# A change to a kernel

A Trainium2 kernel in raw Bass. Each change is traced through the code before it is run; then its result is given, and at the end why.

## The inputs

From the reference program:

~~~python
kernel_name = 'mk_xattn_seq_d4_seqx_r4_14c2b4'
~~~

The reference program's inputs, by name, type and shape:

~~~text
x: float32 [8, 256, 512]
ctx_2048: float32 [8, 256, 512]
mask_BxS2_ik0: int32 [8, 256]
L0_xattn_ln1_w: float32 [512]
L0_xattn_ln1_b: float32 [512]
L0_xattn_ln2_w: float32 [512]
L0_xattn_ln2_b: float32 [512]
L0_xattn_maa_x: float32 [512]
L0_xattn_maa_w1: float32 [512, 160]
L0_xattn_maa_w2: float32 [5, 32, 512]
L0_xattn_maa_stack: float32 [1, 5, 512]
L0_xattn_time_decay: float32 [512]
L0_xattn_td_w1: float32 [512, 64]
L0_xattn_td_w2: float32 [64, 512]
L0_xattn_u: float32 [32, 16, 1]
L0_xattn_Wr: float32 [512, 512]
L0_xattn_Wk: float32 [512, 512]
L0_xattn_Wv: float32 [512, 512]
L0_xattn_Wg: float32 [512, 512]
L0_xattn_Wo: float32 [512, 512]
L0_xattn_gn_w: float32 [512]
L0_xattn_gn_b: float32 [512]
L0_xattn_ffn_maa_k: float32 [512]
L0_xattn_ffn_maa_r: float32 [512]
L0_xattn_Wfk: float32 [512, 512]
L0_xattn_Wfr: float32 [512, 512]
L0_xattn_Wfv: float32 [512, 512]
L1_xattn_q_w: float32 [512, 512]
L1_xattn_q_b: float32 [512]
L1_xattn_kv_w: float32 [512, 1024]
L1_xattn_kv_b: float32 [1024]
L1_xattn_out_w: float32 [512, 512]
L1_xattn_out_b: float32 [512]
L1_xattn_postnorm_w: float32 [512]
L1_xattn_mlp_w1: float32 [512, 2048]
L1_xattn_mlp_b1: float32 [2048]
L1_xattn_mlp_w2: float32 [2048, 512]
L1_xattn_mlp_b2: float32 [512]
L2_xattn_ln1_w: float32 [512]
L2_xattn_ln1_b: float32 [512]
L2_xattn_ln2_w: float32 [512]
L2_xattn_ln2_b: float32 [512]
L2_xattn_maa_x: float32 [512]
L2_xattn_maa_w1: float32 [512, 160]
L2_xattn_maa_w2: float32 [5, 32, 512]
L2_xattn_maa_stack: float32 [5, 512]
L2_xattn_time_decay: float32 [512]
L2_xattn_decay_w1: float32 [512, 64]
L2_xattn_decay_w2: float32 [64, 512]
L2_xattn_faaaa: float32 [32, 16]
L2_xattn_Wr: float32 [512, 512]
L2_xattn_Wk: float32 [512, 512]
L2_xattn_Wv: float32 [512, 512]
L2_xattn_Wg: float32 [512, 512]
L2_xattn_Wo: float32 [512, 512]
L2_xattn_gn_w: float32 [512]
L2_xattn_gn_b: float32 [512]
L2_xattn_ffn_maa_k: float32 [512]
L2_xattn_ffn_maa_r: float32 [512]
L2_xattn_ffn_Wk: float32 [512, 512]
L2_xattn_ffn_Wr: float32 [512, 512]
L2_xattn_ffn_Wv: float32 [512, 512]
L3_xattn_w_q: float32 [512, 512]
L3_xattn_w_k: float32 [512, 512]
L3_xattn_w_v: float32 [512, 512]
L3_xattn_w_o: float32 [512, 512]
L3_xattn_alpha: float32 []
~~~

## The kernel

This version passes the check below. Parts that the changes do not touch are left out, as marked.

~~~python
import numpy as np
from contextlib import ExitStack
import concourse.bass as bass
from concourse import mybir
F32 = mybir.dt.float32
F32R = mybir.dt.float32r
I32 = mybir.dt.int32
ALU = mybir.AluOpType
ACT = mybir.ActivationFunctionType
AX = mybir.AxisListType.X
P = 128
E = 512
NC = E // P
B = 8
T = 256
TT = T // P
S = 16
HT = P // S
DM = 32
DD = 64
NG = 16
EPS = 1e-5
(LN1W, LN1B, MAAX, MAAK, MAAW, MAAV, MAAR, MAAG, DECAY, BONUS,
 GNW, GNB, LN2W, LN2B, FMK, FMR) = range(16)
NPAR = 16
(A_XK, C_OT, A_XW, A_PK, A_XR, A_PD1, C_GNT, A_XG, A_PD2, A_PR, C_WO, A_XV, A_PG, C_XT, A_PV,
 C_FR, A_CF, C_FK, F_XT, A_VT, C_FV, F_W1) = range(22)
NJ = 22
IN_C = (C_OT, C_GNT, C_WO, C_XT, C_FR, C_FK, C_FV)
IN_F = (F_XT, F_W1)
# ... lines 31 to 37 stand in the diff
    return n * per + k
def wait(eng, sem, value):
    if not (isinstance(value, int) and value <= 0):
        eng.wait_ge(sem, value)
def wait_apart(eng, s, sem, value):
    eng.wait_ge(sem, value)
    eng.nop().then_inc(s["parted"], 1)
def in_step(t, j):
    return 0 <= (t - 1 if j in IN_C else t + 2 if j in IN_F else t + 1) < B
class Step:
    def __init__(self, layer, t, u=None):
        tt = t if u is None else u * 2 + t
        self.first_t, self.t, self.parity = t, tt, t % 2
        self.wkv, self.behind = 0 <= t < B, in_step(t, C_OT)
        self.ahead, self.first = in_step(t, A_XK), in_step(t, F_XT)
        self.nb, self.nc = tt + B * layer, tt + (B * layer - 1)
        self.na, self.nf = tt + (B * layer + 1), tt + (B * layer + 2)
# ... lines 55 to 59 left out
    def job(self, j):
        return self.jobs + sum(in_step(self.first_t, i) for i in range(j + 1))
    def fills_before(self, j):
        return self.fills[j % 2] + sum(in_step(self.first_t, i) for i in range(j % 2, j, 2))
    def read(self, j):
        return self.fills_before(j) + 1
def pipeline(eng, layer, body):
    for t in (-2, -1, 0):
        body(Step(layer, t))
    with eng.Fori(0, 2) as u:
        body(Step(layer, 1, u))
# ... lines 71 to 78 stand in the diff
            return ctx.enter_context(nc.sbuf_tensor(tag + name, shape, dt))
        wr, wk, wv, wg, wo = (sb(n, [P, NC, E]) for n in ("wr", "wk", "wv", "wg", "wo"))
        wfk, wfr, wfv = (sb(n, [P, NC, E]) for n in ("wfk", "wfr", "wfv"))
        w1 = sb("w1", [P, NC, 5 * DM])
        w2 = sb("w2", [P, E])
        w2g = sb("w2g", [P, E])
        td1 = sb("td1", [P, NC, DD])
        td2 = sb("td2", [P, E])
        par = sb("par", [P, NPAR, NC])
# ... lines 88 to 100 stand in the diff
        c0, c1, xr = (sb(n, [P, 1024]) for n in ("c0", "c1", "xr"))
        ext2 = sb("ext2", [P, NC, T + 1])
        th = sb("th", [P, 4, T])
        thg = sb("thg", [P, T])
        td = sb("td", [P, T])
        small = sb("small", [P, 384])
        norms = {w: (small[:, o:o + 12].rearrange("p (a b) -> p a b", a=2),
                     small[:, o + 16:o + 20].rearrange("p (a b) -> p a b", a=2),
                     small[:, o + 24:o + 26], small[:, o + 28:o + 30]) for w, o in (("1", 0), ("2", 32))}
        hsum = small[:, 64:128]
        hvar = small[:, 128:192]
        hve = small[:, 192:256]
        hrs = small[:, 256:320]
        coef = small[:, 320:384]
        nhalf = k["nhalf"]
        def cm(x):
# ... lines 117 to 124 stand in the diff
        def step_end(eng, st):
            eng.nop().then_inc(s["step_done"], 1)
            wait_apart(eng, s, s["step_done"], up_to(st.steps, 5, 5))
        def job_of(st, j):
            return D[j % 2], dcm[j % 2]
        with nc.Block() as block:
            @block.sync
            def _(sp):
                def load(sem, *pairs):
                    for dst, name in pairs:
                        sp.dma_start(dst[:, :, :], w[name].rearrange("(c p) n -> p c n", p=P)).then_inc(s[sem], 16)
                sp.dma_start(par[:, :, :], w["par"]).then_inc(s["weights"], 16)
                load("weights", (w1, "w1"))
                def load_ahead():
                    sp.dma_start(w2[:, :], w["w2"][0:P, :]).then_inc(s["weights_a"], 16)
                    sp.wait_ge(s["zeros"], up_to(layer, 7, 2))
                    sp.dma_start(w2g[0:DM, :], w["w2"][P:P + DM, :]).then_inc(s["weights_a"], 16)
                    sp.dma_start(td2[0:DD, :], w["td2"]).then_inc(s["weights_a"], 16)
# ... lines 143 to 159 stand in the diff
                        sp.dma_start(xd[st.t - 1], tm(xr)).then_inc(s["x_stored"], 16)
                        sp.wait_ge(s["x_stored"], up_to(st.nc, 16, 16))
                    step_end(sp, st)
                pipeline(sp, layer, body)
            @block.tensor
            def _(pe):
                pe.wait_ge(s["weights"], up_to(layer, 16 * 2, 16 * 2))
                pe.wait_ge(s["zeros"], up_to(layer, 7, 7))
                def free(st, j):
                    wait(pe, s[f"free{j % 2}"], st.fills_before(j))
# ... lines 170 to 192 left out
                def dense(st, j):
# ... lines 194 to 203 left out
                    elif j == C_XT:
                        pe.wait_ge(s["normed2"], up_to(st.nc, 2, 2))
                        m = transposes_cm(dc, tm(c1))
                    elif j == C_FR:
                        pe.wait_ge(s["mix2"], up_to(st.nc, 8, 4))
                        m = product_tm(dt_, wfr, cm(c1))
                    elif j == C_FK:
                        pe.wait_ge(s["mix2"], up_to(st.nc, 8, 8))
                        m = product_cm(dc, wfk, cm(c1))
                    elif j == C_FV:
                        pe.wait_ge(s["kk"], up_to(st.nc, 1, 1))
# ... lines 215 to 218 left out
                    elif j == F_W1:
                        pe.wait_ge(s["mix0"], up_to(st.nf, 4, 4))
# ... lines 221 to 225 left out
                    elif j in MIXES:
                        f = MIXES[j][0]
                        pe.wait_ge(s["tanh1"], up_to(st.na, 5, 5))
# ... lines 229 to 232 left out
                    elif j in (A_PK, A_PV, A_PR, A_PG):
                        turn, wt = {A_PK: (0, wk), A_PR: (2, wr), A_PG: (3, wg), A_PV: (4, wv)}[j]
                        pe.wait_ge(s["mixed"], up_to(st.na, 5, turn + 1))
                        m = product_cm(dc, wt, cm((m0, m1)[turn % 2]))
                    elif j == A_PD1:
                        pe.wait_ge(s["mixed"], up_to(st.na, 5, 2))
                        for c in range(NC):
                            m = pe.matmul(dt_[0:DD, 0, 0:T], td1[:, c, :], cm(m1)[:, c, :], start=(c == 0), stop=(c == NC - 1))
                    elif j == A_PD2:
                        pe.wait_ge(s["tanh_d"], up_to(st.na, 1, 1))
                        for o in range(NC):
                            m = pe.matmul(dc[:, o, :], td2[:, o * P:(o + 1) * P], td[:, :], start=True, stop=True)
                    elif j == A_CF:
                        pe.wait_ge(s["ruk"], up_to(st.na, 4, 4))
                        for tt in range(TT):
                            for c in range(NC):
                                m = pe.matmul(dt_[:, 0, (tt * NC + c) * HT:(tt * NC + c + 1) * HT],
                                              cm(a0)[:, c, tt * P:(tt + 1) * P], head8[:, :], start=True, stop=True)
                    elif j == A_VT:
# ... lines 252 to 277 stand in the diff
                    if st.first_t == -1:
# ... lines 279 to 289 stand in the diff
                        if st.wkv and g >= 1:
                            reduce_heads(st, g - 1)
                    if st.wkv:
                        reduce_heads(st, NG - 1)
                        pe.wait_ge(s["reduced"], up_to(st.nb, NG, NG))
                    pe.wait_ge(s["dense"], st.job(NJ - 1))
                    step_end(pe, st)
                pipeline(pe, layer, body)
            @block.scalar
            def _(act):
                act.wait_ge(s["weights"], up_to(layer, 16 * 2, 16 * 2))
                act.wait_ge(s["zeros"], up_to(layer, 7, 7))
                def dense(st, j):
                    dt_, dc = job_of(st, j)
                    q = st.parity
                    def made():
                        act.wait_ge(s["dense"], st.job(j))
                    fr = s[f"free{j % 2}"]
# ... lines 308 to 311 left out
                    elif j == C_GNT:
# ... lines 313 to 316 left out
                        m.then_inc(fr, 1)
                    elif j in (C_XT, F_XT):
                        dst, lw, lb, row, batch = ((ext2, LN2W, LN2B, 0, st.t - 1) if j == C_XT
# ... lines 320 to 326 left out
                        m.then_inc(fr, 1)
                    elif j == C_FR:
                        made()
                        act.wait_ge(s["mix2"], up_to(st.nc, 8, 8))
                        act.activation(tm(c0), dt_[:, :, :], ACT.Tanh, scale=0.5).then_inc(fr, 1)
                    elif j == C_FK:
                        made()
                        act.activation(cm(c1), dc, ACT.Relu).then_inc(fr, 1)
                        act.wait_ge(fr, st.read(j))
                        act.activation(c1[:, :], c1[:, :], ACT.Square).then_inc(s["kk"], 1)
                    elif j == F_W1:
                        made()
                        for f in range(4):
                            act.activation(th[f * DM:(f + 1) * DM, f, :], dt_[f * DM:(f + 1) * DM, 0, 0:T],
                                           ACT.Tanh).then_inc(s["tanh1"], 1)
                        act.activation(thg[0:DM, :], dt_[0:DM, 0, T:2 * T], ACT.Tanh).then_inc(s["tanh1"], 1)
                        act.wait_ge(s["tanh1"], up_to(st.nf, 5, 5))
                        act.nop().then_inc(fr, 1)
                    elif j == A_PK:
                        made()
                        act.activation(kT[1 - q][:, :, :], dc, ACT.Copy).then_inc(fr, 1)
                    elif j == A_PR:
                        made()
                        act.activation(rT[1 - q][:, :, :], dc, ACT.Copy).then_inc(fr, 1)
                    elif j == A_PD1:
                        made()
                        act.activation(td[0:DD, :], dt_[0:DD, 0, 0:T], ACT.Tanh).then_inc(s["tanh_d"], 1)
                        act.wait_ge(s["tanh_d"], up_to(st.na, 1, 1))
                        act.nop().then_inc(fr, 1)
                    elif j == A_PD2:
                        made()
                        for c in range(NC):
                            m = act.activation(cm(a0)[:, c, :], dc[:, c, :], ACT.Exp, bias=par[:, DECAY, c:c + 1])
                        m.then_inc(fr, 1)
                        act.wait_ge(fr, st.read(j))
                        act.activation(decay[1 - q][:, :, 1:T + 1], cm(a0), ACT.Exp, scale=-1.0).then_inc(s["decay"], 1)
                    elif j == A_PV:
                        made()
# ... lines 365 to 371 stand in the diff
                        act.activation(cm(a0), dc, ACT.Tanh, scale=0.5).then_inc(s["g_tanh"], 1)
                def wkv(st, g):
                    c, jg = g // 4, g % 4
# ... lines 375 to 392 stand in the diff
                            wkv(st, g)
                            if g % 4 == 1 and g >= 4:
                                read_o(st, g // 4 - 1)
                        for j in SLOTS[g]:
                            if in_step(st.first_t, j):
                                dense(st, j)
                    if st.wkv:
                        read_o(st, NC - 1)
                        act.wait_ge(s["o_read"], up_to(st.nb, NC, NC))
# ... lines 402 to 408 stand in the diff
                pipeline(act, layer, body)
            @block.gpsimd
            def _(pool):
                pool.memset(w2g[:, :], 0.0).then_inc(s["zeros"], 1)
                pool.memset(td2[:, :], 0.0).then_inc(s["zeros"], 1)
                pool.memset(th[:, :, :], 0.0).then_inc(s["zeros"], 1)
                pool.memset(thg[:, :], 0.0).then_inc(s["zeros"], 1)
                pool.memset(td[:, :], 0.0).then_inc(s["zeros"], 1)
                pool.memset(decay[0][:, :, 0:1], 0.0).then_inc(s["zeros"], 1)
                pool.memset(decay[1][:, :, 0:1], 0.0).then_inc(s["zeros"], 1)
                def inverse_root(ssem, var, tmp, out, n, scale):
                    pool.tensor_scalar(tmp, var, scale, EPS, ALU.mult, ALU.add).then_inc(ssem, 1)
                    pool.wait_ge(ssem, up_to(n, 2, 1))
                    pool.tensor_tensor(out, tmp, nhalf[:, :], ALU.pow).then_inc(ssem, 1)
                def dense(st, j):
                    q = st.parity
                    if j == C_WO:
                        _, mv, vare, rstd = norms["2"]
                        wait_apart(pool, s, s["moments2"], up_to(st.nc, 2, 2))
                        inverse_root(s["rstd2"], mv[:, :, 1], vare, rstd, st.nc, 1.0)
                    elif j in MIXES:
                        turn = MIXES[j][1]
# ... lines 431 to 456 stand in the diff
                            inverse_root(s["rstd1"], mv[:, :, 1], vare, rstd, st.nf, 1.0)
                        for j in SLOTS[g]:
                            if in_step(st.first_t, j):
# ... lines 460 to 469 stand in the diff
                    if st.first:
                        pool.wait_ge(s["rstd1"], up_to(st.nf, 2, 2))
                    step_end(pool, st)
                pipeline(pool, layer, body)
            @block.vector
            def _(dve):
                dve.wait_ge(s["weights"], up_to(layer, 16 * 2, 16 * 2))
# ... lines 477 to 483 left out
                def normalise(x, out, n, which):
# ... lines 485 to 487 left out
                    for tt in range(TT):
                        dve.tensor_scalar(out[:, tt, :], x[:, tt, :], mv[:, tt, 0:1], rstd[:, tt:tt + 1],
                                          ALU.subtract, ALU.mult).then_inc(s["normed" + which], 1)
                def inverse_root(sem, n, x, half, y):
# ... lines 492 to 502 left out
                def shift(src, out, sem):
                    dve.tensor_tensor(cm(out), src[:, :, 0:T], src[:, :, 1:T + 1], ALU.subtract).then_inc(sem, 1)
                def mix(out, shifted, src, coef_row, sem):
                    for c in range(NC):
                        dve.scalar_tensor_tensor(out=cm(out)[:, c, :], in0=cm(shifted)[:, c, :],
                                                 scalar=par[:, coef_row, c:c + 1], in1=src[:, c, 1:T + 1],
                                                 op0=ALU.mult, op1=ALU.add).then_inc(sem, 1)
                def dense(st, j):
                    dt_, dc = job_of(st, j)
                    q = st.parity
                    def made():
                        dve.wait_ge(s["dense"], st.job(j))
                    def read(j):
                        dve.wait_ge(s[f"free{j % 2}"], st.read(j))
                    fr = s[f"free{j % 2}"]
                    if j == C_OT:
# ... lines 519 to 524 left out
                        m.then_inc(fr, 1)
# ... lines 526 to 533 left out
                    elif j == C_GNT:
                        read(j)
                        dve.scalar_tensor_tensor(out=cm(c0), in0=cm(c0), scalar=0.5, in1=gT[1 - q][:, :, :],
                                                 op0=ALU.mult, op1=ALU.mult).then_inc(s["gated"], 1)
                    elif j == C_WO:
                        made()
                        dve.wait_ge(s["x_residual"], up_to(st.nc, 16, 16))
                        dve.tensor_tensor(tm(xr), tm(xr), dt_[:, :, :], ALU.add).then_inc(fr, 1)
# ... lines 542 to 544 left out
                    elif j == C_XT:
                        read(j)
                        shift(ext2, c0, s["shifted2"])
                        dve.wait_ge(s["shifted2"], up_to(st.nc, 1, 1))
# ... lines 549 to 552 left out
                    elif j == C_FV:
                        made()
                        read(C_FR)
                        dve.scalar_tensor_tensor(out=tm(c0), in0=tm(c0), scalar=1.0, in1=dt_[:, :, :],
                                                 op0=ALU.add, op1=ALU.mult).then_inc(fr, 1)
                        read(j)
                        dve.scalar_tensor_tensor(out=xr[:, :], in0=c0[:, :], scalar=0.5, in1=xr[:, :],
                                                 op0=ALU.mult, op1=ALU.add).then_inc(s["x_new"], 1)
                    elif j == F_XT:
                        read(j)
                        shift(ext, sx, s["shifted1"])
                        dve.wait_ge(s["shifted1"], up_to(st.nf, 1, 1))
                        mix(m0, sx, ext, MAAX, s["mix0"])
                    elif j in MIXES:
                        f, turn, last = MIXES[j]
                        made()
                        if turn >= 2:
                            dve.wait_ge(s["dense"], st.job(last))
                        for c in range(NC):
                            m = dve.scalar_tensor_tensor(out=cm((m0, m1)[turn % 2])[:, c, :], in0=dc[:, c, :],
                                                         scalar=par[:, MAAK + f, c:c + 1], in1=cm(sx)[:, c, :],
                                                         op0=ALU.add, op1=ALU.mult).then_inc(s["shift_mixed"], 1)
                        dve.wait_ge(s["shift_mixed"], up_to(st.na, 20, 4 * turn + 4))
                        dve.nop().then_inc(fr, 1)
                    elif j == A_PG:
                        dve.wait_ge(s["g_tanh"], up_to(st.na, 1, 1))
                        dve.scalar_tensor_tensor(out=gT[1 - q][:, :, :], in0=cm(a0), scalar=1.0, in1=dc,
                                                 op0=ALU.add, op1=ALU.mult).then_inc(fr, 1)
                        read(j)
                        read(A_PR)
                        read(A_PK)
                        for c in range(NC):
                            dve.scalar_tensor_tensor(out=cm(a0)[:, c, :], in0=rT[1 - q][:, c, :],
                                                     scalar=par[:, BONUS, c:c + 1], in1=kT[1 - q][:, c, :],
                                                     op0=ALU.mult, op1=ALU.mult).then_inc(s["ruk"], 1)
                    elif j == A_CF:
                        made()
                        dve.tensor_copy(coef, dt_[:, 0, 0:TT * NC * HT]).then_inc(fr, 1)
# ... lines 591 to 623 stand in the diff
                            wkv(st, g)
                        if st.behind and g == 1:
                            dve.wait_ge(s["squared"], up_to(st.nc, 1, 1))
                            dve.tensor_reduce(hvar, oP[:, :, :].rearrange("p c (h j) -> p (c h) j", j=S), AX, ALU.add)\
                               .then_inc(s["hvar"], 1)
                            dve.wait_ge(s["hvar"], up_to(st.nc, 1, 1))
                            dve.tensor_scalar(hve, hvar, 1.0 / S, EPS, ALU.mult, ALU.add).then_inc(s["hve"], 1)
                            dve.wait_ge(s["hve"], up_to(st.nc, 1, 1))
                            inverse_root(s["hrs"], st.nc, hve, hvar, hrs)
                        if st.first and C_FK in SLOTS[g]:
                            dve.wait_ge(s["x_loaded"], up_to(st.nf, 16, 16))
                            moments(tm(a0), st.nf, "1")
                        for j in SLOTS[g]:
                            if in_step(st.first_t, j):
                                dense(st, j)
                        if st.first and F_XT in SLOTS[(g + 1) % NG]:
                            if st.ahead:
# ... lines 641 to 647 stand in the diff
                        dve.wait_ge(s["mix0"], up_to(st.nf, 4, 4))
                    if st.behind:
# ... lines 650 to 660 stand in the diff
KT = KEYS // P
F = 2048
NF = F // P
RMS_EPS = 1e-6
MASKED = -3e38
QB, KB, VB, PW, B1 = 0, NC, 2 * NC, 3 * NC, 4 * NC
L_Q, L_KX, L_VX, L_P = 0, 1, 2, 3
# ... lines 668 to 677 left out
    before = sum(i % 2 in buffers for i in L_NEXT) if not isinstance(n, int) or n >= 0 else 0
# ... lines 679 to 681 left out
def latent_layer(nc, k, s, w, ctx_dram, mask, x_src, x_dst):
    ident, nhalf = k["ident"], k["nhalf"]
    with ExitStack() as ctx:
        def sb(name, shape, dt=F32):
            return ctx.enter_context(nc.sbuf_tensor("l_" + name, shape, dt))
# ... lines 687 to 700 left out
        kT = sb("kT", [P, NC, KEYS])
        v = sb("v", [P, KT, E])
        probs = [[sb(f"probs{i}{j}", [P, KEYS]) for j in range(TT)] for i in range(2)]
        ring = sb("ring", [P, 8, KT, T])
# ... lines 705 to 711 left out
        D, V, O = k["D"], k["V"], k["O"]
# ... lines 713 to 721 left out
        xs = x_src.rearrange("b (s p) e -> b p s e", p=P)
# ... lines 723 to 735 left out
        with nc.Block() as block:
            @block.sync
            def _(sp):
# ... lines 739 to 750 left out
                def batch(n):
# ... lines 752 to 769 left out
            def _(pe):
                pe.wait_ge(s["l_weights"], 16 * 6)
                pe.wait_ge(s["l_zeros"], 2)
                def batch(n):
                    def free(j):
# ... lines 775 to 903 left out
            def _(act):
                act.wait_ge(s["l_weights"], 16 * 6)
                def batch(n):
# ... lines 907 to 986 left out
            def _(pool):
# ... lines 988 to 990 left out
                def batch(n, first):
# ... lines 992 to 1012 left out
            def _(dve):
                dve.wait_ge(s["l_weights"], 16 * 6)
                dve.wait_ge(s["l_zeros"], 2)
                def batch(n):
# ... lines 1017 to 1086 left out
        self.n, self.parity = (n if u is None else u * 2 + n), n % 2
# ... lines 1088 to 1101 left out
def cross_layer(nc, k, s, w, ctx_dram, x_src, out):
    ident = k["ident"]
    scale = float(E) ** -0.5
    with ExitStack() as ctx:
        def sb(name, shape, dt=F32):
            return ctx.enter_context(nc.sbuf_tensor("x_" + name, shape, dt))
# ... lines 1108 to 1114 left out
        cT, xT, kT = pair("cT", [P, NC, T]), pair("xT", [P, NC, T]), pair("kT", [P, NC, T])
# ... lines 1116 to 1120 left out
        D, S_, PT_ = k["D"], k["V"], k["O"]
        dcm = [d[:, :, :].rearrange("p b (c t) -> p (b c) t", t=T) for d in D]
        cs = ctx_dram.rearrange("b (s p) e -> b p s e", p=P)
        xs = x_src.rearrange("b (s p) e -> b p s e", p=P)
# ... lines 1125 to 1135 left out
        with nc.Block() as block:
            @block.sync
            def _(sp):
# ... lines 1139 to 1142 left out
                def batch(b):
# ... lines 1144 to 1157 left out
            def _(pe):
# ... lines 1159 to 1171 left out
                def batch(b):
                    def free(j):
# ... lines 1174 to 1233 left out
            def _(act):
                for i, dst in enumerate((wkq, wvo)):
                    for half in range(2):
                        act.wait_ge(s["x_dense"], 2 * i + half + 1)
                        act.activation(dst[:, 2 * half:2 * half + 2, :], D[half][:, :, :], ACT.Copy)\
                           .then_inc(s[f"x_free{half}"], 1)
                def batch(b):
                    def copy(j, dst):
                        i = b.buffer(j)
                        act.wait_ge(s["x_dense"], b.made(j))
                        act.activation(dst[:, :, :], dcm[i], ACT.Copy).then_inc(s[f"x_free{i}"], 1)
# ... lines 1245 to 1251 left out
                    if b.this:
                        act.wait_ge(s["x_dense"], b.made(X_PT))
                        for kt in range(TT):
                            act.activation(pT[:, kt, :], PT_[kt][:, 0:T], ACT.Copy).then_inc(s["x_pt_read"], 1)
# ... lines 1256 to 1261 left out
            def _(dve):
                dve.wait_ge(s["x_weights_v"], 16 * 3)
                def batch(b):
                    def made(j):
                        dve.wait_ge(s["x_dense"], b.made(j))
                    if b.this:
# ... lines 1268 to 1271 left out
                        dve.tensor_scalar(neg, top, -scale, None, ALU.mult).then_inc(s["x_neg"], 1)
                    if b.more:
                        made(X_CT)
                        dve.tensor_copy(cT[1 - b.parity][:, :, :], dcm[0]).then_inc(s["x_free0"], 1)
                    if b.this:
# ... lines 1277 to 1279 left out
                        dve.tensor_scalar(gain, inv, alpha[:, 0:1], None, ALU.mult).then_inc(s["x_gain"], 1)
# ... lines 1281 to 1283 left out
                        for tt in range(TT):
                            dve.scalar_tensor_tensor(out=y[b.parity][:, tt, :], in0=D[1][:, tt, :],
                                                     scalar=gain[:, tt:tt + 1], in1=xtok[b.parity][:, tt, :],
                                                     op0=ALU.mult, op1=ALU.add).then_inc(s["x_y"], 1)
                        dve.wait_ge(s["x_y"], up_to(b.n, TT, TT))
                        dve.nop().then_inc(s["x_free1"], 1)
                    if b.more:
                        made(X_V)
                        dve.tensor_copy(v[1 - b.parity][:, :, :], D[0][:, :, :]).then_inc(s["x_free0"], 1)
# ... lines 1293 to 1302 stand in the diff
CROSS_SEMS = """x_batch_done x_weights x_weights_v x_ctx x_x x_dense x_free0 x_free1 x_exp x_pt_read x_top x_neg
x_inv x_gain x_y x_out""".split()
def four_layers(nc, t, out):
    scratch = [nc.dram_tensor(f"x_after_{i}", [B, T, E], F32, kind="Internal").ap() for i in range(3)]
# ... lines 1307 to 1356 stand in the diff
    }
    for i, pre, names in ((0, "L0_xattn_", ("td_w1", "td_w2", "u", "Wfk", "Wfr", "Wfv")),
                          (1, "L2_xattn_", ("decay_w1", "decay_w2", "faaaa", "ffn_Wk", "ffn_Wr", "ffn_Wv"))):
        td1, td2, u, fk, fr, fv = (a[pre + n] for n in names)
        g = lambda n: a[pre + n]
        stack = g("maa_stack").reshape(5, E)
# ... lines 1363 to 1369 stand in the diff
    kvw, kvb = g("kv_w").reshape(E, E, 2), g("kv_b").reshape(E, 2)
    t |= {"l_wq": g("q_w"), "l_wk": kvw[:, :, 0], "l_wv": kvw[:, :, 1], "l_wo": g("out_w"), "l_w1": g("mlp_w1"),
          "l_w2": g("mlp_w2"),
          "l_par": np.concatenate([cols(v) for v in (g("q_b"), kvb[:, 0], kvb[:, 1], g("postnorm_w"), g("mlp_b1"))], axis=1),
          "l_expand": (np.arange(NH)[:, None] == np.arange(E)[None, :] // DH).astype(np.float32),
          "l_out_b": g("out_b").reshape(1, E), "l_b2": g("mlp_b2").reshape(1, E)}
    g = lambda n: a["L3_xattn_" + n]
    t |= {"x_wq": g("w_q"), "x_wk": g("w_k"), "x_wv": g("w_v"), "x_wo": g("w_o").T, "x_alpha": g("alpha").reshape(1, 1)}
    return {n: np.ascontiguousarray(x) for n, x in t.items()}
# ... lines 1379 to 1389 left out
~~~

## The check

Each version is built for the chip and then run in the instruction-level simulator with its race detector on. The run must end, and the outputs must be finite and agree with the reference within bounds. A version can fail by a data race, a semaphore race, a deadlock, NaN or inf, wrong values, a read of memory that it has not written, or a refusal by the build. The simulator fills memory that was never written with NaN and refuses most reads of bytes that still belong to an earlier tile.

## Change 1, to the kernel above

~~~diff
--- before.py
+++ after.py
@@ -31,7 +31,8 @@
 MIXES = {A_XK: (0, 0, F_XT), A_XW: (1, 1, F_W1), A_XR: (3, 2, A_PK), A_XG: (4, 3, A_PD1), A_XV: (2, 4, A_PR)}
 SLOTS = [[A_XK, C_OT], [A_XW, A_PK], [A_XR, A_PD1], [C_GNT, A_XG], [A_PD2, A_PR], [C_WO], [A_XV, A_PG],
          [C_XT], [A_PV], [C_FR], [A_CF], [C_FK], [F_XT, A_VT], [C_FV], [F_W1], []]
-ON_POOL = (0, 1, 3, 5, 6, 7, 9, 11, 12, 13, 14)
+RING = 8
+LEAD = 4
 NEWTON = 3
 ROOT_STEPS = 2 + 3 * NEWTON
 def up_to(n, per, k):
@@ -71,8 +72,8 @@
         body(Step(layer, 2, u))
     for t in (5, 6, 7, 8):
         body(Step(layer, t))
-def rwkv_layer(nc, layer, k, sems, w, x_src, x_dst):
-    ident, stT, s0, selr, red, head8 = k["ident"], k["stT"], k["s0"], k["selr"], k["red"], k["head8"]
+def rwkv_layer(nc, layer, k, sems, w, x_src, x_dst, v_rows):
+    ident, stT, s0, red, head8 = k["ident"], k["stT"], k["s0"], k["red"], k["head8"]
     tag = f"r{layer}_"
     with ExitStack() as ctx:
         def sb(name, shape, dt=F32):
@@ -88,13 +89,10 @@
         decay = [sb(f"decay{i}", [P, NC, T + 1]) for i in range(2)]
         kT = [sb(f"kT{i}", [P, NC, T]) for i in range(2)]
         rT = [sb(f"rT{i}", [P, NC, T]) for i in range(2)]
-        vhi = [sb(f"vhi{i}", [P, NC, T], F32R) for i in range(2)]
-        vlo = [sb(f"vlo{i}", [P, NC, T], F32R) for i in range(2)]
         gT = [sb(f"gT{i}", [P, NC, T]) for i in range(2)]
         uv = [sb(f"uv{i}", [P, TT, E]) for i in range(2)]
         oP = sb("oP", [P, NC, T])
-        wrep = sb("wrep", [P, 4, T])
-        drive = sb("drive", [P, 4, T])
+        ring = [sb(f"ring{i}", [P, 4, T]) for i in range(RING)]
         state = [sb(f"state{i}", [P, 4, T]) for i in range(2)]
         a0, sx, m0, m1 = (sb(n, [P, 1024]) for n in ("a0", "sx", "m0", "m1"))
         ext = sb("ext", [P, NC, T + 1])
@@ -117,8 +115,9 @@
             return x[:, :].rearrange("p (c t) -> p c t", c=NC)
         def tm(x):
             return x[:, :].rearrange("p (s e) -> p s e", s=TT)
-        D, V, O = k["D"], k["V"], k["O"]
+        D, O = k["D"], k["O"][0]
         dcm = [d[:, :, :].rearrange("p b (c t) -> p (b c) t", t=T) for d in D]
+        wrep, r_now = k["VV"], k["O"][1]
         s = sems
         xs = x_src.rearrange("b (s p) e -> b p s e", p=P)
         xd = x_dst.rearrange("b (s p) e -> b p s e", p=P)
@@ -143,17 +142,38 @@
                     load("weights_a", (td1, "td1"), (wk, "Wk"), (wr, "Wr"), (wg, "Wg"), (wv, "Wv"))
                 def load_behind():
                     load("weights_c", (wo, "Wo"), (wfr, "Wfr"), (wfk, "Wfk"), (wfv, "Wfv"))
+                def store_v(st):
+                    wait_apart(sp, s, s["v"], up_to(st.na, 1, 1))
+                    sp.wait_ge(s["v_edge"], 16)
+                    sp.dma_start(v_rows[1 - st.parity].rearrange("(c p) t -> p c t", p=P)[:, :, 1:T],
+                                 cm(m1)[:, :, 0:T - 1]).then_inc(s["v_stored"], 16)
+                    wait_apart(sp, s, s["v_stored"], up_to(st.na, 16, 16))
+                def load_v(parity, g):
+                    c, jg = g // 4, g % 4
+                    rows = v_rows[parity][c * P + 4 * jg:c * P + 4 * jg + 1, :]
+                    spread = bass.AP(rows.tensor, rows.offset, [[S * T, HT], [0, S], [1, 4 * T]])
+                    sp.dma_start(ring[g % RING][:, :, :].rearrange("p j t -> p (j t)"), spread).then_inc(s[f"v_ring{g % RING}"], 16)
                 def body(st):
                     if st.first_t == -1:
                         load_behind()
                     if st.behind:
                         sp.dma_start(tm(xr), xs[st.t - 1]).then_inc(s["x_residual"], 16)
+                    for g in range(NG):
+                        if g == NG - RING and st.ahead:
+                            store_v(st)
+                        if st.wkv:
+                            wait_apart(sp, s, s["scanned"], up_to(st.nb, NG, g + 1))
+                        if st.wkv and g + RING < NG:
+                            load_v(st.parity, g + RING)
+                        if st.ahead and g + RING >= NG:
+                            load_v(1 - st.parity, g + RING - NG)
+                        if st.first and g == 10:
+                            if st.ahead:
+                                wait_apart(sp, s, s["dense"], st.job(A_CF))
+                            sp.dma_start(tm(a0), xs[st.t + 2]).then_inc(s["x_loaded"], 16)
+                            if st.first_t == -2:
+                                load_ahead()
                     if st.first:
-                        if st.ahead:
-                            wait_apart(sp, s, s["dense"], st.job(A_CF))
-                        sp.dma_start(tm(a0), xs[st.t + 2]).then_inc(s["x_loaded"], 16)
-                        if st.first_t == -2:
-                            load_ahead()
                         wait_apart(sp, s, s["x_loaded"], up_to(st.nf, 16, 16))
                     if st.behind:
                         wait_apart(sp, s, s["x_new"], up_to(st.nc, 1, 1))
@@ -252,26 +272,13 @@
                         pe.wait_ge(s["v"], up_to(st.na, 1, 1))
                         m = transposes_tm(dt_, cm(m1))
                     m.then_inc(s["dense"], 1)
-                def spread_v(st, g):
-                    c, jg = g // 4, g % 4
-                    for half in range(2):
-                        n = 2 * g + half
-                        if n >= 2:
-                            pe.wait_ge(s["kv"], up_to(st.nb, 2 * NG, n - 1))
-                        for i in range(2):
-                            j = 4 * (2 * half + i) + jg
-                            for part in (vhi, vlo):
-                                m = pe.matmul(V[half][:, i * T:(i + 1) * T], selr[:, j, :], part[st.parity][:, c, :],
-                                              start=(part is vhi), stop=(part is vlo))
-                        m.then_inc(s["spread"], 1)
                 def reduce_heads(st, g):
                     c, jg = g // 4, g % 4
-                    if jg == 0 and c >= 2:
-                        pe.wait_ge(s["o_read"], up_to(st.nb, NC, c - 1))
-                    pe.wait_ge(s["rs"] if g not in ON_POOL else s["rs_pool"],
-                               rs_value(st, g))
+                    if jg == 0 and c >= 1:
+                        pe.wait_ge(s["o_read"], up_to(st.nb, NC, c))
+                    pe.wait_ge(s["rs"], up_to(st.nb, NG, g + 1))
                     for q in range(4):
-                        m = pe.matmul(O[c % 2][32 * q:32 * q + 32, 0:T], red[:, jg, :], state[g % 2][:, q, :],
+                        m = pe.matmul(O[32 * q:32 * q + 32, 0:T], red[:, jg, :], state[g % 2][:, q, :],
                                       start=(jg == 0), stop=(jg == 3))
                     m.then_inc(s["reduced"], 1)
                 def body(st):
@@ -279,11 +286,7 @@
                         pe.wait_ge(s["weights_a"], up_to(layer, 16 * 8, 16 * 8))
                     if st.first_t == 1:
                         pe.wait_ge(s["weights_c"], up_to(layer, 16 * 4, 16 * 4))
-                    if st.wkv:
-                        spread_v(st, 0)
                     for g in range(NG):
-                        if st.wkv and g >= 1:
-                            spread_v(st, g)
                         for j in SLOTS[g]:
                             if in_step(st.first_t, j):
                                 dense(st, j)
@@ -365,7 +368,6 @@
                         act.activation(cm(m1), dc, ACT.Copy).then_inc(s["v"], 1)
                         act.wait_ge(s["v"], up_to(st.na, 1, 1))
                         act.nop().then_inc(fr, 1)
-                        act.activation(vhi[1 - q][:, :, :], cm(m1), ACT.Copy).then_inc(s["v_high"], 1)
                     elif j == A_PG:
                         made()
                         act.wait_ge(s["decay"], up_to(st.na, 1, 1))
@@ -375,18 +377,17 @@
                     if jg == 0:
                         if c >= 1:
                             act.wait_ge(s["scanned"], up_to(st.nb, NG, 4 * c))
-                        act.activation(wrep[:, :, :], decay[st.parity][:, c:c + 1, 0:T].broadcast_to([P, 4, T]),
+                        act.activation(wrep[:, :].rearrange("p (j t) -> p j t", t=T),
+                                       decay[st.parity][:, c:c + 1, 0:T].broadcast_to([P, 4, T]),
                                        ACT.Copy).then_inc(s["wrep"], 1)
-                    if g >= 1:
-                        act.wait_ge(s["scanned"], up_to(st.nb, NG, g))
-                    act.activation(drive[:, :, 0:1],
-                                   s0[:, bass.ds(st.t, 1), c, jg:S:4].rearrange("p a j -> p j a"),
-                                   ACT.Copy).then_inc(s["s0_in"], 1)
+                        if c >= 1:
+                            act.wait_ge(s["rs"], up_to(st.nb, NG, 4 * c))
+                        act.activation(r_now[:, 0:T], rT[st.parity][:, c, :], ACT.Copy).then_inc(s["r_now"], 1)
                 def read_o(st, c):
                     act.wait_ge(s["reduced"], up_to(st.nb, NG, 4 * c + 4))
                     if st.behind and c == 0:
                         act.wait_ge(s["hvar"], up_to(st.nc, 1, 1))
-                    act.activation(oP[:, c, :], O[c % 2][:, 0:T], ACT.Copy).then_inc(s["o_read"], 1)
+                    act.activation(oP[:, c, :], O[:, 0:T], ACT.Copy).then_inc(s["o_read"], 1)
                 def body(st):
                     for g in range(NG):
                         if st.wkv:
@@ -402,7 +403,7 @@
                     if st.first:
                         act.wait_ge(s["tanh1"], up_to(st.nf, 5, 5))
                     if st.ahead:
-                        act.wait_ge(s["v_high"], up_to(st.na, 1, 1))
+                        act.wait_ge(s["v"], up_to(st.na, 1, 1))
                     if st.behind:
                         act.wait_ge(s["kk"], up_to(st.nc, 1, 1))
                     step_end(act, st)
@@ -431,26 +432,30 @@
                         pool.wait_ge(s["shift_mixed"], up_to(st.na, 20, 4 * turn + 4))
                         m = cm((m0, m1)[turn % 2])
                         pool.tensor_tensor(m, m, ext[:, :, 1:T + 1], ALU.add).then_inc(s["mixed"], 1)
-                    elif j == A_PV:
-                        pool.wait_ge(s["v_high"], up_to(st.na, 1, 1))
-                        pool.tensor_tensor(vlo[1 - q][:, :, :], cm(m1), vhi[1 - q][:, :, :].bitcast(F32),
-                                           ALU.subtract).then_inc(s["v_low"], 1)
                 def scale_heads(st):
                     pool.wait_ge(s["hrs"], up_to(st.nc, ROOT_STEPS, ROOT_STEPS))
                     v = c1[:, :].rearrange("p (h j) -> p h j", j=S)
                     pool.tensor_tensor(v, v, hrs.unsqueeze(2).broadcast_to([P, TT * NC * HT, S]),
                                        ALU.mult).then_inc(s["gn_scaled"], 1)
-                def wkv(st, g):
-                    if g in ON_POOL:
-                        c = g // 4
-                        pool.wait_ge(s["scanned"], up_to(st.nb, NG, g + 1))
-                        pool.tensor_tensor(state[g % 2][:, :, :], state[g % 2][:, :, :],
-                                           rT[st.parity][:, c:c + 1, :].broadcast_to([P, 4, T]),
-                                           ALU.mult).then_inc(s["rs_pool"], 1)
+                def drive(batch, n, parity, g):
+                    c, jg = g // 4, g % 4
+                    kv = ring[g % RING]
+                    pool.wait_ge(s[f"v_ring{g % RING}"], up_to(n, 16 * (NG // RING), 16 * (g // RING + 1)))
+                    pool.tensor_copy(kv[:, :, 0:1], s0[:, bass.ds(batch, 1), c, jg:S:4].rearrange("p a j -> p j a"))\
+                        .then_inc(s["s0_in"], 1)
+                    pool.tensor_tensor(kv[:, :, 1:T], kv[:, :, 1:T],
+                                       kT[parity][:, c:c + 1, 0:T - 1].broadcast_to([P, 4, T - 1]),
+                                       ALU.mult).then_inc(s["kv"], 1)
+                def drive_ahead(st, g):
+                    if g + LEAD < NG:
+                        if st.wkv:
+                            drive(st.t, st.nb, st.parity, g + LEAD)
+                    elif st.ahead:
+                        pool.wait_ge(s[f"free{A_PK % 2}"], st.read(A_PK))
+                        drive(st.t + 1, st.na, 1 - st.parity, g + LEAD - NG)
                 def body(st):
                     for g in range(NG):
-                        if st.wkv:
-                            wkv(st, g)
+                        drive_ahead(st, g)
                         if st.first and C_FK in SLOTS[g]:
                             _, mv, vare, rstd = norms["1"]
                             wait_apart(pool, s, s["moments1"], up_to(st.nf, 2, 2))
@@ -460,10 +465,8 @@
                                 dense(st, j)
                         if st.behind and g == 1:
                             scale_heads(st)
-                    if st.wkv:
-                        pool.wait_ge(s["rs_pool"], up_to(st.nb, len(ON_POOL), len(ON_POOL)))
                     if st.ahead:
-                        pool.wait_ge(s["v_low"], up_to(st.na, 1, 1))
+                        pool.wait_ge(s["kv"], up_to(st.na, NG, LEAD))
                         pool.wait_ge(s["mixed"], up_to(st.na, 5, 5))
                     if st.behind:
                         pool.wait_ge(s["rstd2"], up_to(st.nc, 2, 2))
@@ -591,33 +594,25 @@
                     elif j == A_VT:
                         made()
                         read(A_CF)
-                        dve.tensor_tensor(uv[1 - q][:, :, :].rearrange("p s (h j) -> p (s h) j", j=S),
-                                          dt_[:, :, :].rearrange("p s (h j) -> p (s h) j", j=S),
-                                          coef.unsqueeze(2).broadcast_to([P, TT * NC * HT, S]), ALU.mult).then_inc(fr, 1)
+                        dve.tensor_tensor(uv[1 - q][:, :, :].rearrange("p s (h b a) -> p (s h) b a", b=4, a=4),
+                                          dt_[:, :, :].rearrange("p s (h a b) -> p (s h) b a", b=4, a=4),
+                                          coef.unsqueeze(2).unsqueeze(3).broadcast_to([P, TT * NC * HT, 4, 4]),
+                                          ALU.mult).then_inc(fr, 1)
                 def wkv(st, g):
                     c = g // 4
-                    k_ = kT[st.parity][:, c:c + 1, 0:T - 1].broadcast_to([P, 2, T - 1])
-                    if g >= 1:
-                        dve.wait_ge(s["scanned"], up_to(st.nb, NG, g))
-                    for half in range(2):
-                        dve.wait_ge(s["spread"], up_to(st.nb, 2 * NG, 2 * g + half + 1))
-                        dve.tensor_tensor(drive[:, 2 * half:2 * half + 2, 1:T],
-                                          V[half][:, :].rearrange("p (i t) -> p i t", i=2)[:, :, 0:T - 1], k_,
-                                          ALU.mult).then_inc(s["kv"], 1)
-                    dve.wait_ge(s["kv"], up_to(st.nb, 2 * NG, 2 * g + 2))
+                    dve.wait_ge(s["kv"], up_to(st.nb, NG, g + 1))
                     dve.wait_ge(s["s0_in"], up_to(st.nb, NG, g + 1))
                     dve.wait_ge(s["wrep"], up_to(st.nb, NC, c + 1))
                     if g >= 2:
                         dve.wait_ge(s["reduced"], up_to(st.nb, NG, g - 1))
-                    dve.tensor_tensor_scan(state[g % 2][:, :, :].rearrange("p j t -> p (j t)"),
-                                           wrep[:, :, :].rearrange("p j t -> p (j t)"),
-                                           drive[:, :, :].rearrange("p j t -> p (j t)"),
+                    dve.tensor_tensor_scan(state[g % 2][:, :, :].rearrange("p j t -> p (j t)"), wrep[:, :],
+                                           ring[g % RING][:, :, :].rearrange("p j t -> p (j t)"),
                                            0.0, ALU.mult, ALU.add).then_inc(s["scanned"], 1)
-                    if g not in ON_POOL:
-                        dve.wait_ge(s["scanned"], up_to(st.nb, NG, g + 1))
-                        dve.tensor_tensor(state[g % 2][:, :, :], state[g % 2][:, :, :],
-                                          rT[st.parity][:, c:c + 1, :].broadcast_to([P, 4, T]),
-                                          ALU.mult).then_inc(s["rs"], 1)
+                    dve.wait_ge(s["scanned"], up_to(st.nb, NG, g + 1))
+                    dve.wait_ge(s["r_now"], up_to(st.nb, NC, c + 1))
+                    dve.tensor_tensor(state[g % 2][:, :, :], state[g % 2][:, :, :],
+                                      r_now[:, 0:T].unsqueeze(1).broadcast_to([P, 4, T]),
+                                      ALU.mult).then_inc(s["rs"], 1)
                 def body(st):
                     for g in range(NG):
                         if st.wkv:
@@ -641,7 +636,7 @@
                                 dve.wait_ge(s["dense"], st.job(A_PV))
                             normalise(tm(a0), tm(m0), st.nf, "1")
                     if st.wkv:
-                        dve.wait_ge(s["rs"], rs_value(st, NG - 1))
+                        dve.wait_ge(s["rs"], up_to(st.nb, NG, NG))
                     if st.ahead:
                         dve.wait_ge(s[f"free{A_VT % 2}"], st.read(A_VT))
                     if st.first:
@@ -650,11 +645,6 @@
                         dve.wait_ge(s["x_new"], up_to(st.nc, 1, 1))
                     step_end(dve, st)
                 pipeline(dve, layer, body)
-def rs_value(st, g):
-    if g in ON_POOL:
-        return up_to(st.nb, len(ON_POOL), ON_POOL.index(g) + 1)
-    mine = [i for i in range(NG) if i not in ON_POOL]
-    return up_to(st.nb, len(mine), mine.index(g) + 1)
 NH = 16
 DH = 32
 KEYS = 2 * T
@@ -1293,10 +1283,10 @@
                     if b.this:
                         batch_end(dve, b)
                 batches(dve, batch)
-RWKV_SEMS = """weights weights_a weights_c zeros step_done dense free0 free1 spread kv s0_in wrep scanned rs rs_pool reduced o_read
+RWKV_SEMS = """weights weights_a weights_c zeros step_done dense free0 free1 kv s0_in wrep r_now scanned rs reduced o_read
+v_stored v_edge v_ring0 v_ring1 v_ring2 v_ring3 v_ring4 v_ring5 v_ring6 v_ring7
 x_residual x_new x_stored x_loaded centred squared hsum hvar hve hrs gn_scaled gated stats1 moments1 rstd1 normed1
-stats2 moments2 rstd2 normed2 shifted1 shifted2 mix0 mix2 kk tanh1 shift_mixed mixed tanh_d decay v v_high
-v_low g_tanh ruk""".split()
+stats2 moments2 rstd2 normed2 shifted1 shifted2 mix0 mix2 kk tanh1 shift_mixed mixed tanh_d decay v g_tanh ruk""".split()
 LATENT_SEMS = """l_batch_done l_weights l_late_weights l_xb l_xnew l_zeros l_ctx l_x l_mask l_bias l_dense l_free0 l_free1 l_scores l_masked
 l_neg l_exp l_values l_o_read l_inv l_scaled l_attended l_residual l_squares l_biased l_rstd l_normed l_new
 l_stored""".split()
@@ -1307,50 +1297,52 @@
     with ExitStack() as ctx:
         def sb(name, shape, dt=F32):
             return ctx.enter_context(nc.sbuf_tensor(name, shape, dt))
-        s = {n: ctx.enter_context(nc.semaphore("s_" + n)) for n in ["constants", "rounded", "parted"] + RWKV_SEMS + LATENT_SEMS + CROSS_SEMS}
+        s = {n: ctx.enter_context(nc.semaphore("s_" + n)) for n in ["constants", "halves", "parted"] + RWKV_SEMS + LATENT_SEMS + CROSS_SEMS}
         k = dict(
             ident=sb("ident", [P, P]), stT=sb("stT", [P, B, 2, NC]), s0=sb("s0", [P, B, NC, S]),
-            selr=sb("selr", [P, S, P], F32R), red=sb("red", [P, 4, 32]), head8=sb("head8", [P, HT]),
-            nhalf=sb("nhalf", [P, TT]),
+            red=sb("red", [P, 4, 32]), head8=sb("head8", [P, HT]),
+            nhalf=sb("nhalf", [P, TT]), edge=sb("edge", [P, 4 * NC]),
             D=[ctx.enter_context(nc.psum_tensor(f"D{i}", [P, 2, 512], F32)) for i in range(2)],
-            V=[ctx.enter_context(nc.psum_tensor(f"V{i}", [P, 512], F32)) for i in range(2)],
+            VV=ctx.enter_context(nc.psum_tensor("V", [P, 1024], F32)),
             O=[ctx.enter_context(nc.psum_tensor(f"O{i}", [P, 512], F32)) for i in range(2)],
         )
-        with nc.sbuf_tensor("sel", [P, S, P], F32) as sel, nc.Block() as block:
+        k["V"] = [k["VV"][:, 512 * i:512 * i + 512] for i in range(2)]
+        v_rows = nc.dram_tensor("v_rows", [2, E, T], F32, kind="Internal").ap()
+        with nc.Block() as block:
             @block.sync
             def _(sp):
-                for dst, name in ((k["ident"], "c_ident"), (sel, "c_sel"), (k["red"], "c_red"), (k["head8"], "c_head8"),
+                for dst, name in ((k["ident"], "c_ident"), (k["red"], "c_red"), (k["head8"], "c_head8"),
                                   (k["stT"], "state_rows"), (k["s0"], "state_heads")):
                     sp.dma_start(dst[tuple([slice(None)] * len(dst.shape))], t[name]).then_inc(s["constants"], 16)
-                sp.wait_ge(s["constants"], 16 * 6)
+                sp.wait_ge(s["halves"], 2)
+                sp.dma_start(v_rows.rearrange("i (c p) t -> p (i c) t", p=P)[:, :, 0:2],
+                             k["edge"][:, :].rearrange("p (x t) -> p x t", t=2))\
+                    .then_inc(s["v_edge"], 16)
+                sp.wait_ge(s["constants"], 16 * 5)
             @block.vector
             def _(dve):
-                dve.memset(k["nhalf"][:, :], -0.5).then_inc(s["rounded"], 1)
-                dve.wait_ge(s["constants"], 16 * 6)
-                dve.tensor_copy(k["selr"][:, :, :], sel[:, :, :]).then_inc(s["rounded"], 1)
-                dve.wait_ge(s["rounded"], 2)
+                dve.memset(k["nhalf"][:, :], -0.5).then_inc(s["halves"], 1)
+                dve.memset(k["edge"][:, :], 0.0).then_inc(s["halves"], 1)
+                dve.wait_ge(s["halves"], 2)
         def rw(i):
             return {n: t[f"r{i}_{n}"] for n in ("w1", "w2", "td1", "td2", "Wk", "Wv", "Wr", "Wg", "Wo", "Wfr", "Wfk", "Wfv", "par")}
-        rwkv_layer(nc, 0, k, s, rw(0), t["x"], scratch[0])
+        rwkv_layer(nc, 0, k, s, rw(0), t["x"], scratch[0], v_rows)
         latent_layer(nc, k, s, {n: t["l_" + n] for n in ("wq", "wk", "wv", "wo", "w1", "w2", "par", "expand", "out_b", "b2")},
                      t["ctx"], t["mask"], scratch[0], scratch[1])
-        rwkv_layer(nc, 1, k, s, rw(1), scratch[1], scratch[2])
+        rwkv_layer(nc, 1, k, s, rw(1), scratch[1], scratch[2], v_rows)
         cross_layer(nc, k, s, {n: t["x_" + n] for n in ("wq", "wk", "wv", "wo", "alpha")}, t["ctx"], scratch[2], out)
 def laid_out(inputs):
     a = {n: np.asarray(x) for n, x in inputs.items()}
     cols = lambda v: v.reshape(-1, P).T
     head = np.arange(P) // S
-    row = np.arange(P) % S
-    sel = np.zeros((P, S, P), np.float32)
-    for j in range(S):
-        sel[:, j, :] = (head[:, None] == head[None, :]) & (row[:, None] == j)
     red = np.zeros((P, 4, 32), np.float32)
     for jg in range(4):
         red[np.arange(P), jg, HT * jg + head] = 1.0
+    by_group = np.arange(E).reshape(E // S, 4, 4).transpose(0, 2, 1).reshape(E)
     ctx = a["ctx_2048"]
     t = {
         "x": a["x"], "ctx": ctx, "mask": a["mask_BxS2_ik0"].reshape(B, 1, T),
-        "c_ident": np.eye(P, dtype=np.float32), "c_sel": sel, "c_red": red,
+        "c_ident": np.eye(P, dtype=np.float32), "c_red": red,
         "c_head8": (head[:, None] == np.arange(HT)[None, :]).astype(np.float32),
         "state_rows": ctx[:, 0:2].reshape(B, 2, NC, P).transpose(3, 0, 1, 2),
         "state_heads": ctx[:, 2:2 + S].reshape(B, NC, P, S).transpose(2, 0, 1, 3),
@@ -1363,7 +1355,7 @@
         vectors = [g("ln1_w"), g("ln1_b"), g("maa_x"), *stack, g("time_decay"), u.reshape(E), g("gn_w"), g("gn_b"),
                    g("ln2_w"), g("ln2_b"), g("ffn_maa_k"), g("ffn_maa_r")]
         t |= {f"r{i}_w1": g("maa_w1"), f"r{i}_w2": g("maa_w2").reshape(5 * DM, E), f"r{i}_td1": td1, f"r{i}_td2": td2,
-              f"r{i}_Wk": g("Wk").T, f"r{i}_Wv": g("Wv").T, f"r{i}_Wr": g("Wr").T, f"r{i}_Wg": g("Wg").T,
+              f"r{i}_Wk": g("Wk").T, f"r{i}_Wv": g("Wv").T[:, by_group], f"r{i}_Wr": g("Wr").T, f"r{i}_Wg": g("Wg").T,
               f"r{i}_Wo": g("Wo").T, f"r{i}_Wfr": fr.T, f"r{i}_Wfk": fk.T, f"r{i}_Wfv": fv.T,
               f"r{i}_par": np.stack([cols(v) for v in vectors], axis=1)}
     g = lambda n: a["L1_xattn_" + n]
~~~

### Trace

1. Hunks in order:
 - Constants: `ON_POOL` goes; `RING = 8` and `LEAD = 4` arrive.
 - Signature: gains `v_rows`; `selr` goes.
 - Buffers: `vhi`, `vlo`, `wrep`, `drive` leave SBUF; eight `ring` tiles [P,4,T] arrive.
 - PSUM: `wrep` is `k["VV"]`, `r_now` is `k["O"][1]`, `O` is one bank.
 - SP: `store_v`, `load_v`, a 16-trip loop, and the x load moved to g == 10.
 - PE: `spread_v` goes; `reduce_heads` waits on `o_read` c and `rs`.
 - ACT: `r_now` copy, no `drive` column, no `vhi`.
 - Pool: `drive` and `drive_ahead` on `v_ring*`, `s0_in`, `kv`.
 - DVE: new `A_VT` pattern, scan from `ring`, product from `r_now`.
 - Setup: semaphores, `edge`, DRAM `v_rows`, `Wv` permuted by `by_group`.

2. Channel order. `by_group` puts old channel 4a+b at position 4b+a. `load_v` starts at row c*128+4*jg, steps 16 rows over 8 heads, repeats 16 times and takes 4 rows. Row 4*jg+i is old channel 4i+jg, the order of `s0[..., jg:S:4]` and of the old j. In `A_VT` output position 4b+a reads permuted position 4a+b, and that position holds old 4b+a. The orders agree. `head8`, `coef` and k are not permuted and need not be.

3. Shift in time. `store_v` writes v[0:T-1] to columns 1:T. Pool multiplies ring columns 1:T by k 0:T-1, and column 0 receives `s0`. Scan column 0 meets decay 0 from the memset. This is the old recurrence. DRAM column 0 is written by the edge DMA: `(x t)` is 16 = 8*2, matching 2*NC rows by 2 columns. The edge source waits for `halves` 2, and `store_v` waits for `v_edge` 16 before overwriting column 1. Nothing unwritten is read.

4. Ring reuse. Batch n, g=0: `v_ring0` reaches 32n+16; g=8 reaches 32n+32. Pool waits exactly these. SP issues g=8 only after `scanned` 16n+1, and scan 0 waited for `kv`, which waited for the first load. So two loads of one slot never share a semaphore in flight. Middle trip g=7 loads 15 after `scanned` 8. Last trip g=15 loads next batch's 7 after `scanned` 16. At t=-1 no scan exists and the new tiles are free.

5. Can the DRAM rows be overwritten early? Batch t+2 uses the half of batch t and is stored in step t+1. Batch t's last load is issued in step t at g=7 and was consumed before `scanned` 16, awaited by SP in that step. `m1` is next written by `A_XW` a step later, while SP has waited `v_stored` at 16*na+16. Both accesses are ordered.

6. Does SP stop anything by blocking? At g=8 it waits for `v`, made in ACT slot 8; current loads 8 to 15 were all issued by g=7, so scans go on. At g=10 it waits `scanned` 11 and dense `A_CF`, a PE slot-10 job fed by `ruk` from slot 6. DVE needs `x_loaded` in slot 11 after its scan 11, whose input needs only earlier loads. Pool at g=12 needs next `v_ring0`, issued at SP g=8; at g=15 it needs ring 3, issued after `scanned` 12. No cycle appears. At t=-2 only the x load and `load_ahead` run.

7. Single `O` bank. PE at g=5 runs `reduce_heads(4)` and waits `o_read` 1; ACT reads at g=5 after `reduced` 4, produced at PE g=4. DVE g=6 needs `reduced` 5. ACT reaches g=5 after slot 4, whose jobs need PE slot 4 and pool slot 2. The same run at g=9 needs ACT through `A_PV`, with `mixed` 5 from pool slot 6. At g=13 ACT must finish `F_XT`, fed by DVE g=11 and PE slot 12, while DVE g=13 needs only `reduced` 12 from PE g=12. It closes at every c; c=3 is read at the tail.

8. `wrep` and `r_now`. ACT rewrites `wrep` after `scanned` 4c and `r_now` after `rs` 4c. For c=1, rs 4 needs `reduced` 2, already possible by PE g=2. For c=0 the step end has waited `rs` 16. PE uses neither bank now. PSUM is D 4 + V 2 + O 2 = 8 banks. The scan takes one PSUM and one SBUF input; the product likewise. The Trainium skill's PSUM page limits a VectorE instruction to one PSUM tensor input, and this holds. Writes are fp32.

9. Pool legality. All of its operands (`ring`, `s0`, `kT`) are SBUF. Ahead drives wait `free1` at `read(A_PK)`, ACT's kT copy. Drives of the current batch read kT behind the step barrier. Old kT is overwritten in slot 1 of the next step; pool waited `kv` NG*na+4, covering its drives of the current batch. `s0_in` and `kv` write disjoint columns, and DVE waits for both.

10. SBUF bytes. Weights and small tables: 65536+9984=75520. decay 8224, k/r/g 24576, uv 8192, oP 4096, ring 32768, state 8192, four tiles 16384, ext 4112, c0/c1/xr 12288, ext2 4112, th/thg/td/small 7680: total 206144. Constants ident 512, stT 256, s0 2048, red 512, head8 32, nhalf 8, edge 64 give 3432. The sum 209576 is below the limit of about 208 KiB. `selr` freed 8192, equal to the layer's net growth.

11. Patterns at the build. `A_VT` has free dims 64, 4, 4: three, matching the skill's three 3-D patterns for tensor_tensor. `load_v` pairs an [8,16,1024] source with a [128,1024] destination, 131072 elements each; whether the builder wants equal shapes is not shown. `k["V"]` becomes slices, and the use `S_[tt][:, 0:T]` still indexes.

12. Semaphore meeting. `kv`, `s0_in`, `scanned`, `rs` and `r_now` each have one incrementing engine; `v_stored` and each `v_ring` have one DMA in flight at a time. `free1` is shared, but PE's fill waits keep its counts in order.

13. Forecast weighing: no fault was met. The riskiest new access is the DMA refill of `ring[g % RING]`, closed by SP's `scanned` g+1 wait. The source shape of that DMA leaves a small build risk. The version is expected to pass.

Verdict before the run: it passes the check (chance of passing: 77 in 100).

### Result

The version passed the check. It also gave the right result on a Trainium2 chip.

## Why change 1 passed

A near version produced NaN or inf:

~~~text
NonfiniteError: v_rows has 512 nan elements, 0.390625%
~~~

From that version to this one (the hunks that bear on the fault; one other is left out):

~~~diff
--- before.py
+++ after.py
@@ -144,8 +144,9 @@
                     load("weights_c", (wo, "Wo"), (wfr, "Wfr"), (wfk, "Wfk"), (wfv, "Wfv"))
                 def store_v(st):
-                    sp.wait_ge(s["v"], up_to(st.na, 1, 1))
+                    wait_apart(sp, s, s["v"], up_to(st.na, 1, 1))
+                    sp.wait_ge(s["v_edge"], 16)
                     sp.dma_start(v_rows[1 - st.parity].rearrange("(c p) t -> p c t", p=P)[:, :, 1:T],
                                  cm(m1)[:, :, 0:T - 1]).then_inc(s["v_stored"], 16)
-                    sp.wait_ge(s["v_stored"], up_to(st.na, 16, 16))
+                    wait_apart(sp, s, s["v_stored"], up_to(st.na, 16, 16))
                 def load_v(parity, g):
                     c, jg = g // 4, g % 4
@@ -1284,5 +1285,5 @@
                 batches(dve, batch)
 RWKV_SEMS = """weights weights_a weights_c zeros step_done dense free0 free1 kv s0_in wrep r_now scanned rs reduced o_read
-v_stored v_ring0 v_ring1 v_ring2 v_ring3 v_ring4 v_ring5 v_ring6 v_ring7
+v_stored v_edge v_ring0 v_ring1 v_ring2 v_ring3 v_ring4 v_ring5 v_ring6 v_ring7
 x_residual x_new x_stored x_loaded centred squared hsum hvar hve hrs gn_scaled gated stats1 moments1 rstd1 normed1
 stats2 moments2 rstd2 normed2 shifted1 shifted2 mix0 mix2 kk tanh1 shift_mixed mixed tanh_d decay v g_tanh ruk""".split()
@@ -1301,5 +1302,5 @@
             ident=sb("ident", [P, P]), stT=sb("stT", [P, B, 2, NC]), s0=sb("s0", [P, B, NC, S]),
             red=sb("red", [P, 4, 32]), head8=sb("head8", [P, HT]),
-            nhalf=sb("nhalf", [P, TT]),
+            nhalf=sb("nhalf", [P, TT]), edge=sb("edge", [P, 4 * NC]),
             D=[ctx.enter_context(nc.psum_tensor(f"D{i}", [P, 2, 512], F32)) for i in range(2)],
             VV=ctx.enter_context(nc.psum_tensor("V", [P, 1024], F32)),
@@ -1307,4 +1308,5 @@
         )
         k["V"] = [k["VV"][:, 512 * i:512 * i + 512] for i in range(2)]
+        v_rows = nc.dram_tensor("v_rows", [2, E, T], F32, kind="Internal").ap()
         with nc.Block() as block:
             @block.sync
@@ -1313,12 +1315,16 @@
                                   (k["stT"], "state_rows"), (k["s0"], "state_heads")):
                     sp.dma_start(dst[tuple([slice(None)] * len(dst.shape))], t[name]).then_inc(s["constants"], 16)
+                sp.wait_ge(s["halves"], 2)
+                sp.dma_start(v_rows.rearrange("i (c p) t -> p (i c) t", p=P)[:, :, 0:2],
+                             k["edge"][:, :].rearrange("p (x t) -> p x t", t=2))\
+                    .then_inc(s["v_edge"], 16)
                 sp.wait_ge(s["constants"], 16 * 5)
             @block.vector
             def _(dve):
                 dve.memset(k["nhalf"][:, :], -0.5).then_inc(s["halves"], 1)
-                dve.wait_ge(s["halves"], 1)
+                dve.memset(k["edge"][:, :], 0.0).then_inc(s["halves"], 1)
+                dve.wait_ge(s["halves"], 2)
         def rw(i):
             return {n: t[f"r{i}_{n}"] for n in ("w1", "w2", "td1", "td2", "Wk", "Wv", "Wr", "Wg", "Wo", "Wfr", "Wfk", "Wfv", "par")}
-        v_rows = nc.dram_tensor("v_rows", [2, E, T], F32, kind="Internal").ap()
         rwkv_layer(nc, 0, k, s, rw(0), t["x"], scratch[0], v_rows)
         latent_layer(nc, k, s, {n: t["l_" + n] for n in ("wq", "wk", "wv", "wo", "w1", "w2", "par", "expand", "out_b", "b2")},
~~~

The easiest place to break is column 0 of `v_rows`. `store_v` writes only `[:, :, 1:T]`, while `load_v` reads whole rows through `[1, 4 * T]`. The simulator fills memory that was never written with NaN, so each element a DMA reads from a float32 scratch tensor such as `v_rows` needs an earlier writer. The message shows that the check also rejects NaN in values that are discarded later.

Here `edge` is memset to 0.0 and its DMA fills `[:, :, 0:2]` of all 2*E rows. `sp.wait_ge(s["v_edge"], 16)` puts that write before `store_v`, which rewrites column 1, and the wait on `v_stored` puts both before the loads.

The near version had no `edge` DMA. One `load_v` reads 128*1024 = 131072 elements, of which 128*4 = 512 are column 0. That is 0.390625%, exactly the message. The message does not name the instruction; `load_v` is the likely reader, since the `store_v` view excludes column 0.

The NaN would not have reached the scan. Pool overwrites `kv[:, :, 0:1]` with `s0` and multiplies only `1:T`. By the code, stale bytes there would therefore not alter the result on a chip; the near version there: not run.

The added `wait_apart` calls do not write column 0 and do not explain the NaN.

The trace in hindsight. The forecast was right. Step 3 decided it: it found the writer of DRAM column 0, the `halves` wait before the edge DMA and the `v_edge` wait before column 1 is overwritten. The closing step called the `ring` refill riskiest; its `scanned` wait holds, but the near version failed on the edge column. Step 11 left open whether the builder takes the [8,16,1024] source against the [128,1024] destination; the pass settles that the build accepts it. Step 12's remark on `free1` rested partly on left-out calls of `free`. The byte total in step 10, 206144 + 3432 = 209576, recounts correctly and leaves about 3,200 below about 212,800.

To carry over. When a change routes data through a DRAM scratch tensor with a shifted, partial store and a full-row load, find the writer of each element the load covers, even those overwritten after the load. Then check that any filler write overlapping the store is ordered before it.
